# A change to a kernel

A Trainium2 kernel in raw Bass. Each change is traced through the code before it is run; then its result is given, and at the end why.

## The inputs

From the reference program:

~~~python
kernel_name = 'mk_prb_d2_jaxref_r8_2739e7'
~~~

The reference program's inputs, by name, type and shape:

~~~text
L0_attn_hidden_states: float32 [4, 512, 256]
L0_attn_w_qkv: float32 [768, 256]
L0_attn_b_qkv: float32 [768]
L0_attn_w_out: float32 [256, 256]
L0_attn_b_out: float32 [256]
L0_ffn_gate_weight: float32 [16, 256]
L0_ffn_w_gate: float32 [16, 256, 176]
L0_ffn_w_up: float32 [16, 256, 176]
L0_ffn_w_down: float32 [16, 176, 256]
L0_ffn_ws_gate: float32 [256, 352]
L0_ffn_ws_up: float32 [256, 352]
L0_ffn_ws_down: float32 [352, 256]
L1_attn_w_qkv: float32 [384, 256]
L1_attn_b_qkv: float32 [384]
L1_attn_w_out: float32 [256, 256]
L1_attn_b_out: float32 [256]
L1_ffn_W1: float32 [7, 256, 256]
L1_ffn_Wg: float32 [7, 256, 256]
L1_ffn_W2: float32 [7, 256, 256]
L1_ffn_Ws1: float32 [256, 256]
L1_ffn_Wsg: float32 [256, 256]
L1_ffn_Ws2: float32 [256, 256]
L1_ffn_gate_w: float32 [256, 7]
L1_ffn_gate_b: float32 [7]
L1_ffn_biases: float32 [7]
~~~

## The kernel

This version passes the check below. Parts that the changes do not touch are left out, as marked.

~~~python
import concourse.bass as bass
from concourse import mybir
from contextlib import ExitStack
P = 128
B, S, H = 4, 512, 256
T = B * S
TT = T // P
KH = H // P
QT = S // P
E0, TOP0, F0, FS0 = 16, 4, 176, 352
E1, TOP1, F1 = 7, 3, 256
NE, TOP, F = (E0, E1), (TOP0, TOP1), (F0, F1)
NPAIR = tuple(-(-(T * k // P + e - 1) // 2) for e, k in zip(NE, TOP))
PAD = 4 * P
ROWS = tuple(-(-2 * n * P // PAD) * PAD for n in NPAIR)
HX = H + 2
WD = 2 * KH * P + H
# ... lines 18 to 21 left out
NCH1 = (E1 + 1) * KH
NFS0, NFS1 = 3, F1 // P
NG, R, HD = 8, 4, 8
EPS = 1e-5
AW0 = KH * 3 * H + KH * H + KH * E0
AW1 = KH * (H + 2 * NG * HD) + KH * H + KH * (E1 + 1)
NJ = T // P
CF0 = P + 1 + E0 * E0 + E1 * E1 + R
CF = CF0 + 2 * P + 16 + 80 + NJ + TT + 4 + 1
AWA = AW1 - KH * H
SBUF0 = 16512
BF = 6 + 3 + 2 * E1 + 2 * H
def program(nc, x_in, aw0_in, aw1_in, ws0_in, moe0_in, moe1_in, pad_in, const_in, bias_in, out):
    f32, f32r = mybir.dt.float32, mybir.dt.float32r
    ALU, ACT, AX = mybir.AluOpType, mybir.ActivationFunctionType, mybir.AxisListType
    ctx = ExitStack()
    with ctx:
# ... lines 39 to 41 left out
        def sem(name):
            return ctx.enter_context(nc.semaphore(name))
        SM, M = 4096, 6688
        x = place("x", 0, [P, TT, H])
        const = place("const", SM, [P, CF])
        bias = place("bias", SM + 832, [P, BF])
# ... lines 48 to 67 left out
        raw0 = place("raw0", stg0, [P, AW0])
        raw1 = [place("raw1_a", M + 40576, [P, AWA]), place("raw1_b", M + 40576 + AWA, [P, AW1 - AWA])]
# ... lines 70 to 82 left out
        ws_raw = place("ws_raw", M, [P, NFS0, WD])
        w_shared = [[place(f"wsh0_{f}", work0 + 2 * WD * f, [P, 2, WD], f32r) for f in range(NFS0)],
                    [place(f"wsh1_{f}", c, [P, 2, WD], f32r) for f, c in enumerate((xt1 + 8192, on1 + 4104))]]
        stage0 = place("stage0", stg0, [P, 3, WR0])
        stage1 = place("stage1", M + 34912, [P, 4, WD])
# ... lines 88 to 91 left out
        xb = [place(f"xb{l}", a, [P, 2, 2, HX]) for l, (a, c) in enumerate(two)]
# ... lines 93 to 99 left out
        yg = [[place(f"yg{l}_{b}", c, [P, TOP[l], QT, H]) for b, c in enumerate(at)] for l, at in
# ... lines 101 to 106 left out
        psum = ctx.enter_context(nc.psum_tensor("psum", [P, 8, 512], f32))
        ident = const[:, 0:P]
        low = [const[:, P + 1:P + 1 + E0 * E0], const[:, P + 1 + E0 * E0:CF0 - R]]
        max_rows = const[:, CF0 - R:CF0]
        before, ones = const[:, CF0:CF0 + P], const[:, CF0 + P:CF0 + 2 * P]
# ... lines 112 to 141 left out
        (w0_hi, w0_lo), _ = attention_weights(0, AW0, 3 * H, E0)
        (w1_hi, w1_lo), _ = attention_weights(1, AW1, H + 2 * NG * HD, E1 + 1)
# ... lines 144 to 154 left out
        qc, kc = tr(KH, 3, S), tr(3, S)
        qs = [tr(S) for _ in range(2)]
        km = [tr(R, S) for _ in range(4)]
        mz = tr(QT, P)
        qm_both = place("qm", on1 + 4104, [P, 2, S], f32r)
        qm = [qm_both[:, n, :] for n in range(2)]
# ... lines 161 to 163 left out
        ot = tf(S)
        mx = tf(2, QT * R)
        rec = tf(QT * R)
        lt = [place("lt0", rt0 + 5088, [P, B, S]), work_f1[:, 1536:1536 + T].rearrange("p (b t) -> p b t", b=B)]
        s_x, s_c = [sem(f"s_xin{b}") for b in range(B)], sem("s_c")
        s_lt, s_lx, s_zero, s_nm = (sem(n) for n in ("s_lt", "s_lx", "s_zero", "s_nm"))
        s_raw, s_split, s_wh = sem("s_raw"), sem("s_split"), sem("s_wh")
        s_dve, s_xb, s_ve, s_rt = sem("s_dve"), sem("s_xb"), sem("s_ve"), sem("s_rt")
        s_xn, s_xnT, s_xh, s_xl = sem("s_xn"), sem("s_xnT"), sem("s_xh"), sem("s_xl")
# ... lines 173 to 177 left out
        f_gu, f_s, f_h, f_hi, f_lo, f_dn, f_y = (sem(n) for n in ("f_gu", "f_s", "f_h", "f_hi", "f_lo", "f_dn", "f_y"))
        s_out = sem("s_out")
        m_mask, m_pre, m_tot, m_slot = (sem(n) for n in ("m_mask", "m_pre", "m_tot", "m_slot"))
        m_init, m_dc, m_scat = sem("m_init"), sem("m_dc"), sem("m_scat")
        m_ws, m_wsh, m_wsl = sem("m_ws"), sem("m_wsh"), sem("m_wsl")
        w_raw, w_hi, w_pool, w_dve = [sem(f"w_raw{i}") for i in range(3)], sem("w_hi"), sem("w_pool"), sem("w_dve")
        m_raw, m_whi, m_wlo, m_ps = [sem(f"m_raw{i}") for i in range(4)], sem("m_whi"), sem("m_wlo"), sem("m_ps")
        m_xb, m_st = ([sem(f"{n}{i}") for i in range(2)] for n in ("m_xb", "m_st"))
        m_ix, m_tx, m_xh, m_xl = (sem(n) for n in ("m_ix", "m_tx", "m_xh", "m_xl"))
        m_u, m_sg, m_h, m_pad = sem("m_u"), sem("m_sg"), sem("m_h"), sem("m_pad")
        m_th, m_hh, m_hl, m_d, m_y = (sem(n) for n in ("m_th", "m_hh", "m_hl", "m_d", "m_y"))
        m_yg, m_fin = [sem(f"m_yg{b}") for b in range(B)], sem("m_fin")
        def pairs(l, n):
            return n + l * NPAIR[0]
        def pairs_by_two(l, step, n):
            return step * (n + l * (NPAIR[0] // 2))
        def tiles(l, n):
            return n + l * B * NFS0
        def batches(l, n):
            return n + l * B
        def layers(l, n):
            return n + l
        def scattered(l, n):
            return n + l * 16 * TT * TOP0
# ... lines 202 to 205 left out
        b_pj, b_kv, b_hi, b_lo, b_vt, b_va = (sem(n) for n in ("b_pj", "b_kv", "b_hi", "b_lo", "b_vt", "b_va"))
        b_qd, b_kd, b_sn, b_mx = (sem(n) for n in ("b_qd", "b_kd", "b_sn", "b_mx"))
        b_m1, b_m2, b_mt, b_qm, b_st, b_ex = (sem(n) for n in ("b_m1", "b_m2", "b_mt", "b_qm", "b_st", "b_ex"))
        b_km = sem("b_km")
        b_pv, b_ot, b_ox, b_rc, b_on, b_nt = (sem(n) for n in ("b_pv", "b_ot", "b_ox", "b_rc", "b_on", "b_nt"))
        b_nh, b_nl, b_o, b_y = (sem(n) for n in ("b_nh", "b_nl", "b_o", "b_y"))
        xg = [nc.dram_tensor(f"xg{l}", (ROWS[l], HX), f32, kind="Internal").ap() for l in range(2)]
        yk = [nc.dram_tensor(f"yk{l}", (TOP[l] * T + PAD, H), f32, kind="Internal").ap() for l in range(2)]
        block = ctx.enter_context(nc.Block())
        SPLIT_A0, SPLIT_A1 = 1, 3
        BY_DVE = (5, 6, 7, 8, 10, 12, 14, 15)
        def low_ready(engine, e):
            if e in BY_DVE:
                engine.wait_ge(w_dve, BY_DVE.index(e) + 1)
            else:
                engine.wait_ge(w_pool, sum(n not in BY_DVE for n in range(e + 1)))
        def expert0(e):
            return wexp[0][:, e * WE0:(e + 1) * WE0]
        def xt_bank(layer, b, k):
            return ((0, 2), (3, 0), (6, 7), (4, 5))[b][k] if layer == 1 else 2 * b + k
        def routes(b, s):
# ... lines 227 to 343 stand in the diff
            nc.gpsimd.memset(zero[:, 1:2], -0.5).then_inc(s_zero, 1)
            pool.wait_ge(s_zero, 2)
            def high(o, i):
                return nc.gpsimd.tensor_tensor(o, i, zero[:, 0:1].broadcast_to([P, i.shape[1]]), ALU.add)
            def root(layer, b):
                pool.wait_ge(s_ve, layer * B + b + 1)
                nc.gpsimd.tensor_tensor(rs[:, 2, b * QT:(b + 1) * QT], rs[:, 0, b * QT:(b + 1) * QT],
                                        zero[:, 1:2].broadcast_to([P, QT]), ALU.pow).then_inc(s_rt, 1)
# ... lines 352 to 357 left out
            def dispatch(l, n):
                k, t = n // TT, n % TT
                if n == 0:
                    pool.wait_ge(m_slot, layers(l, 1))
                    pool.wait_ge(m_init, 2 * 16)
                    pool.wait_ge(s_xn, (l + 1) * TT)
                if t == 0:
                    if k:
                        pool.wait_ge(m_scat, scattered(l, 16 * TT * k))
                    def column(n):
                        return xn[l][:, :, H + n:H + n + 1].rearrange("p t o -> p (t o)")
                    nc.gpsimd.tensor_tensor(column(0), token, choice[:, k:k + 1].broadcast_to([P, TT]), ALU.add).then_inc(m_dc, 1)
# ... lines 370 to 372 left out
                nc.gpsimd.indirect_dma_start(xg[l], bass.IndirectOffsetOnAxis(ap=slot[l][:, at:at + 1], axis=0),
                                             xn[l][:, t, :], None).then_inc(m_scat, 16)
            def results(l, j):
                pool.wait_ge(m_ix, pairs(l, j + 1))
# ... lines 377 to 403 left out
            more = {0: (13,)}
# ... lines 405 to 440 left out
        def _(pe):
# ... lines 442 to 445 left out
            def tokens_t(layer, b):
                pe.wait_ge(s_xn, layer * TT + (b + 1) * QT)
                for k in range(KH):
                    for t in range(QT):
                        ins = nc.tensor.transpose(psum[:, xt_bank(layer, b, k), t * P:(t + 1) * P],
                                                  xn[layer][:, b * QT + t, k * P:(k + 1) * P], ident)
                    ins.then_inc(s_xnT, 1)
# ... lines 453 to 458 left out
            def logits_by_token(layer):
                pe.wait_ge(s_lt, (layer + 1) * B)
                for b in range(B):
                    for t in range(QT):
                        ins = nc.tensor.transpose(psum[:, 4 + b, t * P:(t + 1) * P], lt[layer][:, b, t * P:(t + 1) * P],
                                                  ident)
                ins.then_inc(s_lx, 1)
            def to_tokens(bank, y_hi, y_lo, w_hi, w_lo, first, last):
                for t in range(QT):
                    tok = slice(t * P, (t + 1) * P)
# ... lines 469 to 479 stand in the diff
                    pe.wait_ge(f_h, tiles(l, j - 1))
                tok = slice(k * S, (k + 1) * S)
                for c in range(2):
# ... lines 483 to 487 left out
            def shared_down(l, j, nf):
                k, f = j // nf, j % nf
                pe.wait_ge(f_lo, tiles(l, j + 1))
                if k >= 1 and f == 0:
                    pe.wait_ge(f_y, batches(l, k))
                to_tokens(6, hs_hi[l][:, j % 4, :], hs_lo[l][:, j % 4, :], w_shared[l][f][:, 0, WC:WD], w_shared[l][f][:, 1, WC:WD],
                          f == 0, f == nf - 1).then_inc(f_dn, 1)
            def pair_t(l, j):
                pe.wait_ge(m_xb[j % 2], pairs_by_two(l, 16, j // 2 + 1))
                if j >= 1:
                    pe.wait_ge(m_xl, pairs(l, j))
# ... lines 499 to 502 left out
                ins.then_inc(m_tx, 1)
            def pair_up(l, j, off):
                width = 2 * F[l]
                pe.wait_ge(m_xl, pairs(l, j + 1))
                if j >= 2:
                    pe.wait_ge(m_h, pairs(l, j - 1))
# ... lines 509 to 627 left out
            pe.wait_ge(s_split, SPLIT_A0)
            for b in range(B):
                pe.wait_ge(s_xl, 2 * b + 2)
# ... lines 631 to 634 left out
            shared_up(0, 1, NFS0)
            pe.wait_ge(s_lc, 1)
            for j in range(B * NFS0):
# ... lines 638 to 644 stand in the diff
            pe.wait_ge(m_tot, layers(0, 1))
            project0(4, 6, 0, 4)
            pe.wait_ge(f_y, batches(0, B))
# ... lines 648 to 657 left out
            pe.wait_ge(m_y, pairs(0, NPAIR[0]))
            NP, NQ = NG * QT * R, NG * QT
            def project(n, b1, o):
                for i in range(KH):
                    ins = mm3(o, w1_hi[0][:, i, n * P:(n + 1) * P], w1_lo[0][:, i, n * P:(n + 1) * P],
                              xt_hi[1][:, i, bass.ts(b1, S)], xt_lo[1][:, i, bass.ts(b1, S)], i == 0, i == KH - 1)
                ins.then_inc(b_pj, 1)
            def values_by_key(o):
                for t in range(QT):
# ... lines 667 to 676 stand in the diff
                if g >= 1 or i >= 2:
                    pe.wait_ge(b_ex, b * (2 * NQ) + (g * 2 * QT + i - 1))
                for r in (2 * h, 2 * h + 1):
                    ins = nc.tensor.matmul(psum[:, 3 + 2 * h + r % 2, :], km[g % 4][:, r, t * P:(t + 1) * P],
                                           qm[g % 2], start=True, stop=True)
                ins.then_inc(b_st, 1)
            def values(b, g, t):
                pe.wait_ge(b_ex, b * (2 * NQ) + ((g * QT + t) * 2 + 2))
                if t == 0 and g >= 1:
                    pe.wait_ge(b_ot, b * NG + g)
                if t == 0 and g % NG == 0:
                    pe.wait_ge(b_va, b + (g // NG + 1))
                for r in range(R):
                    ins = nc.tensor.matmul(psum[32 * r:32 * r + 32, 7, :], va[:, t, g % NG, :], pt[t % 2][:, r, :],
                                           start=(t == 0), stop=(t == QT - 1), tile_position=(0, 32 * r))
# ... lines 692 to 708 stand in the diff
                turn = turns(s, following)
                for i in range(QT * R):
                    if i == 0:
                        if front:
                            pe.wait_ge(b_kd, b * (NG * R * 16) + (s + 1) * R * 16)
# ... lines 714 to 749 stand in the diff
                    values(b, s - 1, QT - 2)
                    values(b, s - 1, QT - 1)
            def sequence(b, last):
                for s in range(2, NG + (1 if last else 2)):
                    stage(b, s, last)
                if last:
                    pe.wait_ge(b_on, b * NG + NG)
                    outputs_t(b, NG - 1)
            def sum_results(b, bank):
                pe.wait_ge(m_yg[b], 16 * TOP0)
# ... lines 760 to 765 left out
            tokens_t(1, 0)
            sum_results(2, 6)
            pe.wait_ge(s_split, SPLIT_A1)
            pe.wait_ge(s_xl, 2 * B + 2)
            project(2, 0, psum[:, 0, :])
            project(0, 0, psum[:, 2, :])
            pe.wait_ge(s_ve, B + 2)
            sum_results(3, 4)
# ... lines 774 to 785 stand in the diff
            logits_by_token(1)
            pe.wait_ge(s_lc, 2)
            stage(0, 1, False)
# ... lines 789 to 792 left out
            pe.wait_ge(b_on, B * NG + 1)
            for b in range(B):
                for k in range(KH):
# ... lines 796 to 798 left out
                    ins.then_inc(b_nt, 1)
# ... lines 800 to 806 left out
            def after_outputs(bank):
                pe.wait_ge(b_y, bank // 2 + 1)
            routed(1, after_outputs)
            pe.wait_ge(m_wlo, NCH1)
            pe.wait_ge(m_h, pairs(1, NPAIR[1]))
            shared_up(1, 0, NFS1)
            shared_up(1, 1, NFS1)
            pe.wait_ge(m_y, pairs(1, NPAIR[1]))
# ... lines 815 to 819 left out
        def _(act):
# ... lines 821 to 826 left out
            def normalised(layer, b):
                act.wait_ge(s_nm, layer * B + b + 1)
                for t in range(b * QT, (b + 1) * QT):
                    nc.scalar.activation(xn[layer][:, t, 0:H], x[:, t, :], ACT.Identity, scale=rs[:, 4, t:t + 1],
                                         bias=rs[:, 7, t:t + 1]).then_inc(s_xn, 1)
# ... lines 832 to 969 left out
            def compact(n, b1, o, at):
                act.wait_ge(b_pj, b1 * 3 + (at + 1))
                if not (isinstance(b1, int) and b1 == 0):
                    if n < 2:
                        act.wait_ge(b_qd, b1 * (NG * 16) - (1 - n) * (NG // 2) * 16)
                    else:
                        act.wait_ge(b_kd, b1 * (NG * R * 16))
                if n < 2:
                    for i in range(2):
                        ins = nc.scalar.activation(qc[:, n, i, :], o, ACT.Identity, bias=bq1[:, n:n + 1])
                    ins.then_inc(b_hi, 1)
                else:
                    nc.scalar.activation(kv[:], o, ACT.Identity, bias=bq1[:, 2:3]).then_inc(b_kv, 1)
                    for i in (0, 2):
                        ins = nc.scalar.activation(kc[:, i, :], o, ACT.Identity, bias=bq1[:, 2:3])
                    ins.then_inc(b_hi, 1)
            def outputs(b, g):
# ... lines 987 to 989 left out
                copy(ot[:], psum[:, 7, :]).then_inc(b_ot, 1)
            def stage(b, s, last):
                back, following = s >= 1, not last and s >= 1
                if s >= 2:
                    outputs(b, s - 2)
                for t in range(QT):
                    if isinstance(b, int) and (b, s, t) == (0, 2, 1):
                        gating_exp(E1, 2, TT)
                    if back:
                        g = s - 1
                        for h in range(2):
                            act.wait_ge(b_st, b * (2 * NG * QT) + ((g * QT + t) * 2 + h + 1))
                            if g * QT + t >= 2:
                                act.wait_ge(b_pv, b * (NG * QT) + (g * QT + t - 1))
# ... lines 1004 to 1010 stand in the diff
            high_parts(1, 0)
            normalised(1, 1)
            compact(2, 0, psum[:, 0, :], 0)
# ... lines 1014 to 1020 stand in the diff
            for b in range(B):
                logits(1, b, psum[:, 4 + b, :])
            stage(0, 1, False)
            for s in range(2, NG + 2):
                stage(0, s, False)
# ... lines 1026 to 1030 left out
            def weights_high(n):
                act.wait_ge(m_raw[n % 4], 16 * (n // 4 + 1))
# ... lines 1033 to 1038 left out
                copy(o, stage1[:, n % 4, :]).then_inc(m_whi, 1)
            act.wait_ge(m_scat, scattered(1, 16 * TT * TOP1))
            for n in range(2 * B):
                act.wait_ge(b_nt, n + 1)
                b, k = n // KH, n % KH
                copy(on_hi[:, k, b * S:(b + 1) * S], psum[:, n, :]).then_inc(b_nh, 1)
# ... lines 1045 to 1053 left out
        def _(dve):
# ... lines 1055 to 1069 left out
            def root(layer, b):
                tiles = slice(b * QT, (b + 1) * QT)
                ve, r0, t1, rstd = (rs[:, i, tiles] for i in (0, 2, 3, 4))
                dve.wait_ge(s_rt, layer * B + b + 1)
                then(v.tensor_tensor(t1, r0, r0, ALU.mult))
                then(v.tensor_tensor(t1, t1, ve, ALU.mult))
                then(v.tensor_scalar(t1, t1, -0.5, 1.5, ALU.mult, ALU.add))
                then(v.tensor_tensor(rstd, r0, t1, ALU.mult))
                v.scalar_tensor_tensor(out=rs[:, 7, tiles], in0=mv[:, tiles, 0], scalar=-1.0, in1=rstd,
                                       op0=ALU.mult, op1=ALU.mult).then_inc(s_nm, 1)
            def low_parts(layer, b):
                for k in range(KH):
                    dve.wait_ge(s_xh, layer * 2 * B + b * KH + k + 1)
                    tok = slice(b * S, (b + 1) * S)
                    v.tensor_tensor(xt_lo[layer][:, k, tok], psum[:, xt_bank(layer, b, k), :], xt_hi[layer][:, k, tok].bitcast(f32),
                                    ALU.subtract).then_inc(s_xl, 1)
# ... lines 1086 to 1097 left out
            def note(ins):
                done[0] += 1
                ins.then_inc(s_dve, 1)
# ... lines 1101 to 1108 left out
            def mask_steps(l):
# ... lines 1110 to 1136 left out
                note(v.tensor_copy(fi[:], i8[:, :, 0:k]))
                yield
                noted()
                note(v.tensor_tensor(oh[:].rearrange("p t k e -> p (t k) e"),
                                     fi[:].rearrange("p t k -> p (t k)").unsqueeze(2).broadcast_to([P, TT * k, e]),
                                     numbers[:, 0:e].unsqueeze(1).broadcast_to([P, TT * k, e]), ALU.is_equal))
                yield
# ... lines 1144 to 1157 stand in the diff
                p, fi, oh, tmp, base = pr[:, :, 0:e], q["fi"], q["oh"], q["tmp"], q["base"]
                scan = q["scan0"], q["scan1"]
                cnt, nblk, first_block = scan[0][:, 24, :], small[:, 0:e], small[:, 16:16 + e]
# ... lines 1161 to 1289 left out
            def combine1(b):
                dve.wait_ge(f_y, batches(1, b + 1))
# ... lines 1292 to 1303 left out
            for b in range(B):
                dve.wait_ge(s_x[b], 16)
# ... lines 1306 to 1312 left out
            v.tensor_tensor(awr[0][:, AW0:2 * AW0], raw0[:], awr[0][:, 0:AW0].bitcast(f32),
                            ALU.subtract).then_inc(s_split, 1)
            low_parts(0, 2)
            low_parts(0, B - 1)
            take_logits(0, E0)
            exponents(0)
            to_mask, to_slots = mask_steps(0), slot_steps(0)
            def routing0(j, half):
                if j < 6:
# ... lines 1322 to 1328 stand in the diff
            dve.wait_ge(s_xb, 1)
            shared(0, NFS0, routing0)
            for _ in to_slots:
                pass
            dve.wait_ge(f_y, batches(0, B))
            dve.wait_ge(s_c, 32)
# ... lines 1335 to 1340 left out
            def attention0(b, last):
                for t in range(QT):
                    dve.wait_ge(a_sc, b * QT + (t + 1))
                    v.reduce_max(sm[:, 0, t:t + 1], psum[:, t, :], AX.X).then_inc(a_m, 1)
# ... lines 1345 to 1383 left out
            dve.wait_ge(m_scat, scattered(0, 16 * TT * TOP0))
# ... lines 1385 to 1402 left out
            NP = NG * QT * R
            def compact(n, b1, o, at):
                dve.wait_ge(b_hi, b1 * 3 + (at + 1))
                if n < 2:
                    v.scalar_tensor_tensor(out=qc[:, n, 2, :], in0=o, scalar=bq1[:, n:n + 1],
                                           in1=qc[:, n, 0, :].bitcast(f32), op0=ALU.add, op1=ALU.subtract).then_inc(b_lo, 1)
                else:
                    v.tensor_tensor(kc[:, 1, :], kv[:], kc[:, 0, :].bitcast(f32), ALU.subtract).then_inc(b_lo, 1)
            def values_by_key(b1, o):
                dve.wait_ge(b_vt, b1 + 1)
                v.tensor_copy(va[:, :, :, 0:HD], o.rearrange("p (t c) -> p t c", c=P)[:, :, 64:128]
# ... lines 1414 to 1420 stand in the diff
                                o[:, :, 0:HD].rearrange("p (t r) d -> p t r d", r=R),
                                rec[:].rearrange("p (t r) -> p t r", r=R).unsqueeze(3).broadcast_to([P, QT, R, HD]),
                                ALU.mult).then_inc(b_on, 1)
            def stage(b, s, last, early={}):
                front, following = not (last and s == NG), not last and s >= 1
                turn = turns(s, following)
                first = isinstance(b, int) and b == 0
                for i in range(QT * R):
                    if i in early:
                        early[i]()
# ... lines 1431 to 1448 stand in the diff
                    dve.wait_ge(b_mx, b * NP + (s + 1) * QT * R)
                    if s >= 1:
                        dve.wait_ge(b_mt, b * NG + s)
                    m = mx[:, s % 2, :].rearrange("p (t r) -> p t r", r=R)
                    z = mz[:, :, 24 * R:26 * R].rearrange("p t (r n) -> p t r n", n=2)
                    v.tensor_scalar(z[:, :, :, 0], m, -1.0, None, ALU.mult).then_inc(b_m1, 1)
# ... lines 1455 to 1472 stand in the diff
                stage(0, s, False)
            for _ in to_slots1:
                pass
                pass
            for b in range(1, B - 1):
                for s in range(2, NG + 2):
                    stage(b, s, False)
# ... lines 1480 to 1482 left out
            dve.wait_ge(m_scat, scattered(1, 16 * TT * TOP1))
# ... lines 1484 to 1494 left out
            def all_results():
                for b in range(B):
                    for _ in combine1(b):
                        yield
                    v.memset(rs[:, 7, b:b + 1], 0.0).then_inc(m_fin, 1)
# ... lines 1500 to 1507 left out
def kernel(**inputs):
# ... lines 1509 to 1543 left out
    const = zeros(P, CF)
# ... lines 1545 to 1560 left out
    bias = np.concatenate([columns(a["L0_attn_b_qkv"]), columns(a["L1_attn_b_qkv"]),
# ... lines 1562 to 1569 left out
    for name, value in host.items():
        arrays[f"in_{name}"] = np.ascontiguousarray(value)
        args.append(nc.dram_tensor(f"in_{name}", value.shape, mybir.dt.float32, kind="ExternalInput").ap())
    args.append(nc.dram_tensor("out_0", (T, H), mybir.dt.float32, kind="ExternalOutput").ap())
# ... lines 1574 to 1576 left out
~~~

## The check

Each version is built for the chip and then run in the instruction-level simulator with its race detector on. The run must end, and the outputs must be finite and agree with the reference within bounds. A version can fail by a data race, a semaphore race, a deadlock, NaN or inf, wrong values, a read of memory that it has not written, or a refusal by the build. The simulator fills memory that was never written with NaN and refuses most reads of bytes that still belong to an earlier tile.

## Change 1, to the kernel above

~~~diff
--- before.py
+++ after.py
@@ -227,117 +227,15 @@
             return isinstance(b, int) and b == 0 and s == NG
         def turns(s, following):
             never = QT * R
-            if s == NG + 1:
-                return {"maxima": 1, "project": never, "values": 4, "outputs": 14}
-            if following and NG - 3 <= s < NG:
-                return {"maxima": 1, "project": 13, "values": never, "outputs": 11}
-            return {"maxima": 1, "project": never, "values": never, "outputs": 14}
-        @block.sync
-        def _(sp):
-            for b in range(B):
-                sp.dma_start(x[:, b * QT:(b + 1) * QT, :],
-                             x_in[b * S:(b + 1) * S, :].rearrange("(p t) h -> p t h", t=QT)).then_inc(s_x[b], 16)
-            sp.dma_start(const[:], const_in).then_inc(s_c, 16)
-            sp.dma_start(bias[:], bias_in).then_inc(s_c, 16)
-            sp.dma_start(raw0[:], aw0_in).then_inc(s_raw, 16)
-            sp.dma_start(ws_raw[:], ws0_in.rearrange("(f p) c -> p f c", p=P)).then_inc(m_ws, 16)
-            sp.wait_ge(s_split, SPLIT_A0)
-            for l in range(2):
-                n = ROWS[l] // PAD
-                sp.dma_start(xg[l].rearrange("(n p) h -> n p h", p=PAD),
-                             pad_in[l * PAD:(l + 1) * PAD, :].unsqueeze(0).broadcast_to([n, PAD, HX])).then_inc(m_init, 16)
-            def load_expert(e):
-                if e >= 3:
-                    low_ready(sp, e - 3)
-                sp.dma_start(stage0[:, e % 3, :], moe0_in[e * P:(e + 1) * P, :]).then_inc(w_raw[e % 3], 16)
-            def load_pair(l, j):
-                if j >= 2:
-                    sp.wait_ge(m_tx, pairs(l, j - 1))
-                    sp.wait_ge(m_ix, pairs(l, j - 1))
-                sp.dma_start(xb[l][:, j % 2], xg[l][j * 2 * P:(j + 1) * 2 * P, :].rearrange("(n p) h -> p n h", p=P)
-                             ).then_inc(m_xb[j % 2], 16)
-            def load_results(l, b, k):
-                r = k * T + b * S
-                sp.dma_start(yg[l][b][:, k], yk[l][r:r + S, :].rearrange("(p t) h -> p t h", t=QT)).then_inc(m_yg[b], 16)
-            for e in range(8):
-                load_expert(e)
-            sp.wait_ge(m_scat, scattered(0, 16 * TT * TOP0))
-            load_pair(0, 0)
-            load_pair(0, 1)
-            for e in range(8, 11):
-                load_expert(e)
-            more = {2: (11, 12), 3: (13,), 4: (14,), 5: (15,)}
-            for j in range(2, NPAIR[0]):
-                load_pair(0, j)
-                for e in more.get(j, ()):
-                    load_expert(e)
-                if j == 12:
-                    low_ready(sp, 13)
-                    low_ready(sp, E0 - 1)
-                    sp.dma_start(raw1[0][:], aw1_in[:, 0:AWA]).then_inc(s_raw, 16)
-                    sp.dma_start(raw1[1][:], aw1_in[:, AWA:AW1]).then_inc(s_raw, 16)
-            sp.wait_ge(s_split, SPLIT_A1)
-            for i in range(2):
-                sp.wait_ge(m_st[i], pairs_by_two(0, 32, NPAIR[0] // 2))
-            for b in range(B):
-                load_results(0, b, 0)
-                load_results(0, b, 1)
-            def stack_keys(u):
-                b, g = u // NG, u % NG
-                if g == 0:
-                    sp.wait_ge(b_lo, 3 * b + (2 if b else 1))
-                if u:
-                    sp.wait_ge(b_kd, u * R * 16)
-                if u < 4:
-                    sp.wait_ge(b_km, u + 3)
-                else:
-                    sp.wait_ge(b_st, 2 * QT * (u - 3))
-                for r in range(R):
-                    sp.dma_start(km[u % 4][24 * r:24 * r + 24, r, :].bitcast(f32),
-                                 kc[g * HD:(g + 1) * HD].bitcast(f32)).then_inc(b_kd, 16)
-            def stack_queries(u):
-                b, g = u // NG, u % NG
-                if g % 4 == 0:
-                    sp.wait_ge(b_lo, 3 * b + (3 if g else 1 if b else 2))
-                if u:
-                    sp.wait_ge(b_qd, u * 16)
-                if u >= 2:
-                    sp.wait_ge(b_qm, u - 1)
-                else:
-                    sp.wait_ge(b_km, u + 1)
-                sp.dma_start(qs[u % 2][0:24 * R, :].bitcast(f32),
-                             qc[g % 4 * 32:g % 4 * 32 + 32, g // 4].bitcast(f32)).then_inc(b_qd, 16)
-            for u in range(B * NG):
-                stack_keys(u)
-                stack_queries(u)
-            def load_weights(n):
-                if n >= 4:
-                    sp.wait_ge(m_wlo, n - 3)
-                sp.dma_start(stage1[:, n % 4, :], moe1_in[n * P:(n + 1) * P, :]).then_inc(m_raw[n % 4], 16)
-            for n in range(4):
-                load_weights(n)
-            sp.wait_ge(m_scat, scattered(1, 16 * TT * TOP1))
-            sp.wait_ge(b_nt, 2 * B)
-            load_pair(1, 0)
-            load_pair(1, 1)
-            for n in range(4, 10):
-                load_weights(n)
-            for j in range(2, NPAIR[1]):
-                load_pair(1, j)
-                for n in (2 * j + 6, 2 * j + 7):
-                    if n < NCH1:
-                        load_weights(n)
-            for i in range(2):
-                sp.wait_ge(m_st[i], pairs_by_two(1, 32, len(range(i, NPAIR[1], 2))))
-            for b in range(B):
-                for k in range(TOP1):
-                    load_results(1, b, k)
-            for b in range(B):
-                sp.wait_ge(f_y, batches(1, b + 1))
-                sp.wait_ge(m_fin, b + 1)
-                sp.dma_start(out[b * S:(b + 1) * S, :].rearrange("(p t) h -> p t h", t=QT),
-                             x[:, b * QT:(b + 1) * QT, :]).then_inc(s_out, 16)
-            sp.wait_ge(s_out, 16 * B)
+            return {"maxima": 0, "outputs": 7, "values": 4 if s == NG + 1 else never,
+                    "project": 13 if following and NG - 3 <= s < NG else never}
+        ring, read = {}, []
+        def next_bank(engine, use, reader, value):
+            if len(read) >= 3:
+                engine.wait_ge(*read[-3])
+            ring[use] = psum[:, (len(read) + 1) % 3, :]
+            read.append((reader, value))
+            return ring[use]
         @block.gpsimd
         def _(pool):
             nc.gpsimd.memset(zero[:, 0:1], 0.0).then_inc(s_zero, 1)
@@ -469,11 +367,11 @@
                     ins = mm3(psum[:, bank + t // 2, (t % 2) * H:(t % 2 + 1) * H], y_hi[:, tok], y_lo[:, tok],
                               w_hi, w_lo, first and t % 2 == 0, last and t % 2 == 1)
                 return ins
-            def prefix(l, bank):
+            def prefix(l, o):
                 pe.wait_ge(m_mask, layers(l, 1))
                 m, n = rt[l]["mask"][:].rearrange("p t e -> p (t e)"), TT * NE[l]
-                nc.tensor.matmul(psum[:, bank, 0:n], before, m, start=True, stop=True)
-                nc.tensor.matmul(psum[:, bank, 256:256 + n], ones, m, start=True, stop=True).then_inc(m_pre, 1)
+                nc.tensor.matmul(o[:, 0:n], before, m, start=True, stop=True)
+                nc.tensor.matmul(o[:, 256:256 + n], ones, m, start=True, stop=True).then_inc(m_pre, 1)
             def shared_up(l, j, nf):
                 k, f = j // nf, j % nf
                 if j >= 2:
@@ -638,7 +536,7 @@
                 if j + 2 < B * NFS0:
                     shared_up(0, j + 2, NFS0)
                 if j == 6:
-                    prefix(0, 4)
+                    prefix(0, psum[:, 4, :])
                 shared_down(0, j, NFS0)
             pe.wait_ge(f_h, tiles(0, B * NFS0))
             project0(0, 4, 0, 0)
@@ -667,10 +565,9 @@
                     ins = nc.tensor.transpose(o[:, t * P:(t + 1) * P], kv[:, t * P:(t + 1) * P], ident)
                 ins.then_inc(b_vt, 1)
             def scores(b, g, i):
-                if not (isinstance(b, int) and b * NG + g == 0 and i < 2):
-                    pe.wait_ge(b_mx, b * NP + (g * QT * R + i - 1))
+                n = b * NP + g * QT * R + i
                 t, r = i // R, i % R
-                nc.tensor.matmul(psum[:, 1 + i % 2, :], qs[g % 2][:, t * P:(t + 1) * P],
+                nc.tensor.matmul(next_bank(pe, ("scores", n), b_mx, n + 1), qs[g % 2][:, t * P:(t + 1) * P],
                                  km[g % 4][:, r, :], start=True, stop=True).then_inc(b_sn, 1)
             def scores_t(b, g, i):
                 t, h = i // 2, i % 2
@@ -692,17 +589,18 @@
                 ins.then_inc(b_pv, 1)
             def outputs_t(b, g):
                 pe.wait_ge(b_ot, b * NG + (g + 1))
+                o = next_bank(pe, ("outputs", b * NG + g), b_on, b * NG + g + 2)
                 for t in range(QT):
-                    ins = nc.tensor.transpose(psum[:, 0, t * P:(t + 1) * P], ot[:, t * P:(t + 1) * P], ident)
+                    ins = nc.tensor.transpose(o[:, t * P:(t + 1) * P], ot[:, t * P:(t + 1) * P], ident)
                 ins.then_inc(b_ox, 1)
             def maxima_t(b, g):
                 pe.wait_ge(b_m2, b * NG + (g + 1))
+                o = next_bank(pe, ("maxima", b * NG + g), b_qm, b * NG + g + 1)
                 for t in range(QT):
-                    ins = nc.tensor.transpose(psum[:, 0, t * P:(t + 1) * P],
-                                              mz[:, t].bitcast(f32), ident)
+                    ins = nc.tensor.transpose(o[:, t * P:(t + 1) * P], mz[:, t].bitcast(f32), ident)
                 ins.then_inc(b_mt, 1)
-            TRANSPOSED = (3, 4, 6, 7, 10, 11, 13, 15)
-            VALUED = (8, 12)
+            TRANSPOSED = (4, 6, 7, 8, 12, 13, 15, 15)
+            VALUED = (9, 14)
             def stage(b, s, last, early={}):
                 front, back = not (last and s == NG), s >= 1
                 following = not last and s >= 1
@@ -714,36 +612,28 @@
                             pe.wait_ge(b_qd, b * (NG * 16) + (s + 1) * 16)
                     if front:
                         scores(b, s, i)
-                    if i in (0, 2) and s >= 2:
-                        values(b, s - 2, QT - 2 + i // 2)
                     if i == turn["maxima"] and back:
-                        if s == 2:
-                            pe.wait_ge(b_on, b * NG + 1)
-                        if not last and s in (NG - 2, NG - 1, NG):
-                            pe.wait_ge(b_lo, b * 3 + (s - (NG - 2) + 4))
-                        elif s >= 3:
-                            pe.wait_ge(b_on, b * NG + (s - 1))
                         maxima_t(b, s - 1)
                     if i == TRANSPOSED[0] and back:
                         pe.wait_ge(b_qm, b * NG + s)
                     if back:
-                        if i in TRANSPOSED:
-                            scores_t(b, s - 1, TRANSPOSED.index(i))
+                        for n in range(2 * QT):
+                            if TRANSPOSED[n] == i:
+                                scores_t(b, s - 1, n)
                         if i in VALUED:
                             values(b, s - 1, VALUED.index(i))
+                    if i == 2 and s >= 2:
+                        values(b, s - 2, QT - 2)
+                        values(b, s - 2, QT - 1)
+                    if i == turn["outputs"] and s >= 2:
+                        outputs_t(b, s - 2)
                     if i == turn["project"]:
-                        pe.wait_ge(b_on, b * NG + s)
-                        project((0, 2, 1)[s - (NG - 3)], b + 1, psum[:, 0, :])
-                    if s == NG + 1 and i == turn["values"]:
-                        values_by_key(psum[:, 0, :])
-                    if i == turn["outputs"] and s >= 2:
-                        if s == NG + 1:
-                            pe.wait_ge(b_va, b + 2)
-                        if routes(b, s):
-                            pe.wait_ge(m_tot, layers(1, 1))
-                        outputs_t(b, s - 2)
+                        n = b * 3 + s - (NG - 3) + 4
+                        project((0, 2, 1)[s - (NG - 3)], b + 1, next_bank(pe, ("projection", n), b_lo, n))
+                    if i == turn["values"]:
+                        values_by_key(next_bank(pe, ("values", b + 1), b_va, b + 2))
                     if routes(b, s) and i == 12:
-                        prefix(1, 0)
+                        prefix(1, next_bank(pe, "totals", m_tot, layers(1, 1)))
                     if s == 0 and i in early:
                         early[i]()
                 if not front:
@@ -774,12 +664,12 @@
             pe.wait_ge(b_hi, 1)
             tokens_t(1, 1)
             def last_projection():
-                pe.wait_ge(s_xl, 2 * B + 4)
-                project(1, 0, psum[:, 0, :])
-                pe.wait_ge(b_kv, 1)
+                project(1, 0, psum[:, 3, :])
+            def first_values():
+                pe.wait_ge(b_lo, 3)
                 values_by_key(psum[:, 3, :])
-            stage(0, 0, False, {3: last_projection, 7: lambda: tokens_t(1, 2), 11: lambda: tokens_t(1, 3)})
-            pe.wait_ge(b_lo, 3)
+            stage(0, 0, False, {1: lambda: pe.wait_ge(s_xl, 2 * B + 4), 3: last_projection, 7: lambda: tokens_t(1, 2),
+                                11: lambda: tokens_t(1, 3), 12: first_values})
             pe.wait_ge(s_xl, 2 * B + 8)
             for b in range(B):
                 logits(1, b, psum[:, 4 + b, :])
@@ -1004,7 +894,7 @@
                             nc.scalar.activation(pt[t % 2][:, 2 * h:2 * h + 2, :], psum[:, 3 + 2 * h:5 + 2 * h, :],
                                                  ACT.Exp, scale=float(HD) ** -0.5).then_inc(b_ex, 1)
                     if t == 2 and following and NG - 3 <= s < NG:
-                        compact((0, 2, 1)[s - (NG - 3)], b + 1, psum[:, 0, :], s - (NG - 3))
+                        compact((0, 2, 1)[s - (NG - 3)], b + 1, ring["projection", b * 3 + s - (NG - 3) + 4], s - (NG - 3))
                 if last and s == NG:
                     outputs(b, s - 1)
             normalised(1, 0)
@@ -1014,7 +904,7 @@
             compact(0, 0, psum[:, 2, :], 1)
             high_parts(1, 1)
             normalised(1, 2)
-            compact(1, 0, psum[:, 0, :], 2)
+            compact(1, 0, psum[:, 3, :], 2)
             high_parts(1, 2)
             normalised(1, 3)
             high_parts(1, 3)
@@ -1144,14 +1034,14 @@
                 noted()
                 v.reduce_sum(mask[:], oh[:].rearrange("p t k e -> p t e k"), AX.X).then_inc(m_mask, 1)
                 yield
-            def place_totals(l, bank):
+            def place_totals(l, o):
                 e, q = NE[l], rt[l]
                 note(v.memset(q["scan0"][:], 0.0))
                 note(v.memset(q["scan1"][:], 0.0))
                 noted()
                 dve.wait_ge(m_pre, layers(l, 1))
-                note(v.tensor_copy(q["scan0"][:, 9:25, :], psum[:, bank, 256:256 + TT * e].rearrange("p (t e) -> p t e", e=e)))
-                v.tensor_copy(q["base"][:], psum[:, bank, 0:TT * e].rearrange("p (t e) -> p t e", e=e)).then_inc(m_tot, 1)
+                note(v.tensor_copy(q["scan0"][:, 9:25, :], o[:, 256:256 + TT * e].rearrange("p (t e) -> p t e", e=e)))
+                v.tensor_copy(q["base"][:], o[:, 0:TT * e].rearrange("p (t e) -> p t e", e=e)).then_inc(m_tot, 1)
                 dve.wait_ge(m_tot, layers(l, 1))
             def slot_steps(l):
                 e, k, q, nb = NE[l], TOP[l], rt[l], 2 * NPAIR[l]
@@ -1322,7 +1212,7 @@
                     for _ in range(4):
                         next(to_mask, None)
                 if j == 7 and half == 0:
-                    place_totals(0, 4)
+                    place_totals(0, psum[:, 4, :])
                 if j >= 7:
                     for _ in range(3):
                         next(to_slots, None)
@@ -1414,7 +1304,7 @@
                               .rearrange("p t (g d) -> p t g d", d=HD)).then_inc(b_va, 1)
             def normalise(b, g):
                 dve.wait_ge(b_ox, b * NG + (g + 1))
-                o = psum[:, 0, :].rearrange("p (q c) -> p q c", c=32)
+                o = ring["outputs", b * NG + g].rearrange("p (q c) -> p q c", c=32)
                 v.reciprocal(rec[:].unsqueeze(2), o[:, :, HD:HD + 1]).then_inc(b_rc, 1)
                 dve.wait_ge(b_rc, b * NG + (g + 1))
                 v.tensor_tensor(on[:, bass.ts(b, QT), g * 32:(g + 1) * 32].rearrange("p t (r d) -> p t r d", d=HD),
@@ -1431,18 +1321,21 @@
                     if first and 3 <= s < NG:
                         next(to_mask1, None)
                     if routes(b, s) and i == 13:
-                        place_totals(1, 0)
+                        place_totals(1, ring["totals"])
                     if first and s > NG:
                         next(to_slots1, None)
                     if i == turn["maxima"] + 1 and s >= 1:
                         dve.wait_ge(b_mt, b * NG + s)
-                        v.tensor_tensor(qm[(s - 1) % 2], psum[:, 0, :], qs[(s - 1) % 2].bitcast(f32),
+                        v.tensor_tensor(qm[(s - 1) % 2], ring["maxima", b * NG + s - 1], qs[(s - 1) % 2].bitcast(f32),
                                         ALU.add).then_inc(b_qm, 1)
+                    if i == turn["project"] + 2:
+                        compact((0, 2, 1)[s - (NG - 3)], b + 1, ring["projection", b * 3 + s - (NG - 3) + 4], s - (NG - 3))
                     if front:
-                        dve.wait_ge(b_sn, b * NP + (s * QT * R + i + 1))
-                        v.reduce_max(mx[:, s % 2, i:i + 1], psum[:, 1 + i % 2, :], AX.X).then_inc(b_mx, 1)
+                        n = b * NP + s * QT * R + i
+                        dve.wait_ge(b_sn, n + 1)
+                        v.reduce_max(mx[:, s % 2, i:i + 1], ring["scores", n], AX.X).then_inc(b_mx, 1)
                     if s == NG + 1 and i == turn["values"] + 1:
-                        values_by_key(b + 1, psum[:, 0, :])
+                        values_by_key(b + 1, ring["values", b + 1])
                     if i == turn["outputs"] + 1 and s >= 2:
                         normalise(b, s - 2)
                 if front:
@@ -1455,18 +1348,16 @@
                     dve.wait_ge(b_m1, b * NG + (s + 1))
                     v.scalar_tensor_tensor(out=z[:, :, :, 1], in0=m, scalar=-1.0, in1=z[:, :, :, 0].bitcast(f32),
                                            op0=ALU.mult, op1=ALU.subtract).then_inc(b_m2, 1)
-                if following and NG - 3 <= s < NG:
-                    compact((0, 2, 1)[s - (NG - 3)], b + 1, psum[:, 0, :], s - (NG - 3))
             compact(2, 0, psum[:, 0, :], 0)
             compact(0, 0, psum[:, 2, :], 1)
             clear()
             v.memset(rec[:], 0.0).then_inc(b_on, 1)
             to_mask1, to_slots1 = mask_steps(1), slot_steps(1)
             stage(0, 0, False, {1: lambda: low_parts(1, 1), 2: lambda: combine0(2, 6), 3: lambda: moments(1, 2),
-                                4: lambda: root(1, 2), 5: lambda: values_by_key(0, psum[:, 3, :]),
+                                4: lambda: root(1, 2),
                                 6: lambda: combine0(3, 4), 7: lambda: moments(1, 3), 8: lambda: root(1, 3),
-                                9: lambda: compact(1, 0, psum[:, 0, :], 2), 10: lambda: low_parts(1, 2),
-                                13: lambda: low_parts(1, 3)})
+                                9: lambda: compact(1, 0, psum[:, 3, :], 2), 10: lambda: low_parts(1, 2),
+                                13: lambda: low_parts(1, 3), 14: lambda: values_by_key(0, psum[:, 3, :])})
             take_logits(1, E1)
             exponents(1)
             for s in range(1, NG + 2):
~~~

### Trace

1. The hunks, in the diff's order.
 - Old 227 to 343: the `turns` table is rewritten. `ring`, `read` and `next_bank` are added over PSUM banks 0 to 2. Every line from `@block.sync` through `sp.wait_ge(s_out, 16 * B)` carries a minus sign.
 - `prefix`: takes an operand `o` instead of a bank; `prefix(0, psum[:, 4, :])`.
 - `scores`, `outputs_t`, `maxima_t`: banks come from `next_bank`; `TRANSPOSED` and `VALUED` are new.
 - PE `stage`: waits on `b_on`, `b_lo`, `b_va`, `m_tot` move into `next_bank`.
 - Early PE work: `last_projection` goes to bank 3; `first_values` is added.
 - ACT: `compact` reads `ring` or bank 3.
 - DVE: `place_totals` takes an operand `o` instead of a bank (`psum[:, 4, :]` or `ring["totals"]`); the changed lines of `normalise`, `stage`, `compact` and `values_by_key` read `ring` or bank 3.

2. Bank rotation. `next_bank` returns `(len(read) + 1) % 3`. Scores 0, 1, 2 get banks 1, 2, 0; score 3 gets bank 1 and first waits on `read[-3]`, which is `(b_mx, 1)`, the reduction of score 0. For an outputs entry the value is `b * NG + g + 2`; the `rec` memset gives `b_on` 1 and each normalise adds one, so normalise 0 gives 2. That matches. A middle trip, s = 3: score, then `maxima_t(b, 2)` at i = 0 with value `b_qm` 3, which the DVE reaches at i = 1. The counts close.

3. Do the first three uses of banks 1, 2, 0 meet older readers? Bank 2 held `project(0, 0, psum[:, 2, :])` and bank 0 held `project(2, 0, psum[:, 0, :])`, then `xt_bank(1, 1, 1)` = 0. The early entry at i = 1 waits `s_xl` for 2B + 4, so the low parts of tokens 1 are done before score 2 takes bank 0. Score 0 waits `b_qd`, whose only printed DMA, `stack_queries(0)`, followed `b_lo` 2, so both compacts were over. That closing line sat in `stack_queries`, inside the removed block, so the removal must be followed.

4. Bank 3 early. `project(1, 0, psum[:, 3, :])` comes after the i = 1 wait, so bank 3 of `xt_bank(1, 1, 0)` has been read. `first_values` waits `b_lo` 3, the DVE compact of that bank, and DVE `values_by_key(0, psum[:, 3, :])` at 14 follows it. Closed by `pe.wait_ge(b_lo, 3)`.

5. Are `ring` keys present when ACT and DVE are traced? PE stands before both in the file. A DVE read `ring["projection", n]` happens at i = 15 (`13 + 2`) only for s in 5, 6, 7, where PE enters it at 13. For `project` = 16 the test `i == 18` is never met. `ring["values", b + 1]` is entered at i = 4 of s = 9 and read at 5. `ring["totals"]` is entered at 12 and read at 13. The names agree.

6. ACT order at t = 2: the compact needs `b_pj` from PE i = 13. Score transposes 4 and 5 are issued at 12 and 13, before the project line, and 6 and 7 at 15. ACT exponentials of t = 2 therefore need nothing after the project. No cycle shows there.

7. Was the sync block moved? The first hunk's header is `-227,117 +227,15`: 15 new lines are three of context, nine added and three of context. The next hunk is `-469 +367`, an offset of -102, exactly the net loss. The last hunk is `-1455,18 +1348,16`. No hunk adds a `dma_start`, a `load_pair` or an `@block.sync`. The block is gone, not moved.

8. Which waits lose their producer? The removed lines include `.then_inc(s_x[b], 16)`, `.then_inc(s_c, 16)` twice, `.then_inc(s_raw, 16)`, `m_ws`, `m_init`, `w_raw`, `m_xb`, `m_yg`, `b_kd`, `b_qd`, `m_raw` and `s_out`. The waits stay:
 - DVE: `for b in range(B): dve.wait_ge(s_x[b], 16)`; `dve.wait_ge(s_c, 32)`.
 - Pool: `pool.wait_ge(m_init, 2 * 16)`.
 - PE: `pe.wait_ge(m_xb[j % 2], ...)`, `pe.wait_ge(b_kd, ...)`, `pe.wait_ge(m_yg[b], 16 * TOP0)`.
 - ACT: `act.wait_ge(m_raw[n % 4], ...)`.

9. Could another engine supply `s_x`? The one printed DMA off the sync queue is Pool's `indirect_dma_start`, which increments `m_scat`. In the passing code the sync block gives each `s_x[b]` exactly the 16 that is waited for. Some lines of the other engines are left out, but the diff leaves them unchanged, and no printed line of them loads `x`.

10. First trip by hand. DVE reaches `dve.wait_ge(s_x[0], 16)` with the semaphore at 0; the printed program holds nothing that raises it. Behind it on that queue stands the split of `raw0` that increments `s_split`. PE stops at `pe.wait_ge(s_split, SPLIT_A0)`, value 1, which needs that DVE instruction. Pool finishes two memsets; its `root` would wait `s_ve`, whose statistics need `x`, and `dispatch` would wait `m_init`. ACT `normalised` waits `s_nm`, which DVE `root` raises. All four stand still.

11. Could a read of unwritten bytes come first? `x`, `const`, `raw0` are unwritten, but the printed first uses stand behind `s_x`, `s_split`, `s_xl`. What ACT does at its start is left out. `out` is also never written, but the run does not get that far. The Trainium skill names an unsatisfiable set of semaphore waits as a usual cause of a kernel hang.

12. Weighing. The bank ring appears sound on its counts. The removal of the whole sync program is met first and on every schedule: `dve.wait_ge(s_x[b], 16)` at b = 0 has no printed increment left. A refusal by the build for unused inputs or a NaN on an unseen ACT line is possible but less likely. The forecast is a hang.

Verdict before the run: it deadlocks (chance of passing: 2 in 100).

### Result

The version deadlocked.

~~~text
DeadlockException: Deadlock detected!
simulate(): machine quiescent with 36 timeline(s) still parked — deadlock:
  core 0 I-1190: parked on SemWait { wait: SyncWait { sync_type: semaphore, id: 104, ant_name: Some("s_c"), wait_mode: sem_ge_imm, wait_value: Some(32), wait_reg: None }, receive_overhead_ns: 12 }
  core 0 I-15184: parked on SemWait { wait: SyncWait { sync_type: semaphore, id: 108, ant_name: Some("s_nm"), wait_mode: sem_ge_imm, wait_value: Some(1), wait_reg: None }, receive_overhead_ns: 8 }
  core 0 I-157: parked on SemWait { wait: SyncWait { sync_type: semaphore, id: 114, ant_name: Some("s_ve"), wait_mode: sem_ge_imm, wait_value: Some(1), wait_reg: None }, receive_overhead_ns: 35 }
[cut]
~~~

## Trying a fix

Steps 7, 8 and 10 found this fault. The printed waits, `s_c` for 32, `s_nm` for 1 and `s_ve` for 1, belong to that stall; the rest of the 36 timelines is cut. The deleted `@block.sync` program must return whole, beside the new bank ring.

~~~diff
--- before.py
+++ after.py
@@ -237,4 +237,110 @@
             read.append((reader, value))
             return ring[use]
+        @block.sync
+        def _(sp):
+            for b in range(B):
+                sp.dma_start(x[:, b * QT:(b + 1) * QT, :],
+                             x_in[b * S:(b + 1) * S, :].rearrange("(p t) h -> p t h", t=QT)).then_inc(s_x[b], 16)
+            sp.dma_start(const[:], const_in).then_inc(s_c, 16)
+            sp.dma_start(bias[:], bias_in).then_inc(s_c, 16)
+            sp.dma_start(raw0[:], aw0_in).then_inc(s_raw, 16)
+            sp.dma_start(ws_raw[:], ws0_in.rearrange("(f p) c -> p f c", p=P)).then_inc(m_ws, 16)
+            sp.wait_ge(s_split, SPLIT_A0)
+            for l in range(2):
+                n = ROWS[l] // PAD
+                sp.dma_start(xg[l].rearrange("(n p) h -> n p h", p=PAD),
+                             pad_in[l * PAD:(l + 1) * PAD, :].unsqueeze(0).broadcast_to([n, PAD, HX])).then_inc(m_init, 16)
+            def load_expert(e):
+                if e >= 3:
+                    low_ready(sp, e - 3)
+                sp.dma_start(stage0[:, e % 3, :], moe0_in[e * P:(e + 1) * P, :]).then_inc(w_raw[e % 3], 16)
+            def load_pair(l, j):
+                if j >= 2:
+                    sp.wait_ge(m_tx, pairs(l, j - 1))
+                    sp.wait_ge(m_ix, pairs(l, j - 1))
+                sp.dma_start(xb[l][:, j % 2], xg[l][j * 2 * P:(j + 1) * 2 * P, :].rearrange("(n p) h -> p n h", p=P)
+                             ).then_inc(m_xb[j % 2], 16)
+            def load_results(l, b, k):
+                r = k * T + b * S
+                sp.dma_start(yg[l][b][:, k], yk[l][r:r + S, :].rearrange("(p t) h -> p t h", t=QT)).then_inc(m_yg[b], 16)
+            for e in range(8):
+                load_expert(e)
+            sp.wait_ge(m_scat, scattered(0, 16 * TT * TOP0))
+            load_pair(0, 0)
+            load_pair(0, 1)
+            for e in range(8, 11):
+                load_expert(e)
+            more = {2: (11, 12), 3: (13,), 4: (14,), 5: (15,)}
+            for j in range(2, NPAIR[0]):
+                load_pair(0, j)
+                for e in more.get(j, ()):
+                    load_expert(e)
+                if j == 12:
+                    low_ready(sp, 13)
+                    low_ready(sp, E0 - 1)
+                    sp.dma_start(raw1[0][:], aw1_in[:, 0:AWA]).then_inc(s_raw, 16)
+                    sp.dma_start(raw1[1][:], aw1_in[:, AWA:AW1]).then_inc(s_raw, 16)
+            sp.wait_ge(s_split, SPLIT_A1)
+            for i in range(2):
+                sp.wait_ge(m_st[i], pairs_by_two(0, 32, NPAIR[0] // 2))
+            for b in range(B):
+                load_results(0, b, 0)
+                load_results(0, b, 1)
+            def stack_keys(u):
+                b, g = u // NG, u % NG
+                if g == 0:
+                    sp.wait_ge(b_lo, 3 * b + (2 if b else 1))
+                if u:
+                    sp.wait_ge(b_kd, u * R * 16)
+                if u < 4:
+                    sp.wait_ge(b_km, u + 3)
+                else:
+                    sp.wait_ge(b_st, 2 * QT * (u - 3))
+                for r in range(R):
+                    sp.dma_start(km[u % 4][24 * r:24 * r + 24, r, :].bitcast(f32),
+                                 kc[g * HD:(g + 1) * HD].bitcast(f32)).then_inc(b_kd, 16)
+            def stack_queries(u):
+                b, g = u // NG, u % NG
+                if g % 4 == 0:
+                    sp.wait_ge(b_lo, 3 * b + (3 if g else 1 if b else 2))
+                if u:
+                    sp.wait_ge(b_qd, u * 16)
+                if u >= 2:
+                    sp.wait_ge(b_qm, u - 1)
+                else:
+                    sp.wait_ge(b_km, u + 1)
+                sp.dma_start(qs[u % 2][0:24 * R, :].bitcast(f32),
+                             qc[g % 4 * 32:g % 4 * 32 + 32, g // 4].bitcast(f32)).then_inc(b_qd, 16)
+            for u in range(B * NG):
+                stack_keys(u)
+                stack_queries(u)
+            def load_weights(n):
+                if n >= 4:
+                    sp.wait_ge(m_wlo, n - 3)
+                sp.dma_start(stage1[:, n % 4, :], moe1_in[n * P:(n + 1) * P, :]).then_inc(m_raw[n % 4], 16)
+            for n in range(4):
+                load_weights(n)
+            sp.wait_ge(m_scat, scattered(1, 16 * TT * TOP1))
+            sp.wait_ge(b_nt, 2 * B)
+            load_pair(1, 0)
+            load_pair(1, 1)
+            for n in range(4, 10):
+                load_weights(n)
+            for j in range(2, NPAIR[1]):
+                load_pair(1, j)
+                for n in (2 * j + 6, 2 * j + 7):
+                    if n < NCH1:
+                        load_weights(n)
+            for i in range(2):
+                sp.wait_ge(m_st[i], pairs_by_two(1, 32, len(range(i, NPAIR[1], 2))))
+            for b in range(B):
+                for k in range(TOP1):
+                    load_results(1, b, k)
+            for b in range(B):
+                sp.wait_ge(f_y, batches(1, b + 1))
+                sp.wait_ge(m_fin, b + 1)
+                sp.dma_start(out[b * S:(b + 1) * S, :].rearrange("(p t) h -> p t h", t=QT),
+                             x[:, b * QT:(b + 1) * QT, :]).then_inc(s_out, 16)
+            sp.wait_ge(s_out, 16 * B)
         @block.gpsimd
         def _(pool):
~~~

The restored program supplies the input loads, later reloads and output stores, and its `b_lo`, `b_qm` and `b_st` waits still match the order of the new trips. `next_bank` and the new tables stay. The risk is a second fault that the early hang hid: a bank of the ring reused before its reader, or a cycle at the compact of i = 15. The printed counts close, so a pass is likely. Chance of passing: 85 in 100.

The patched version passed the check.

The pass confirms that the missing sync program was the fault and that its old waits fit the new order of the trips in the simulator; the patched version was not run on a chip. The patch cures the fault. It restores the block line for line and adds no wait that the kernel lacked before the change. It gives up nothing of the bank ring, the new tables or the move to bank 3, and no other printed place needs mending.

## Why change 1 failed

The rule that decides the case comes from the code and the message: a `wait_ge` whose count no remaining increment can reach never ends. Before the change the `@block.sync` program stood beside the other engines' programs and supplied these counts. A chip would likely hang too; the Trainium skill's page on debugging hangs lists an unsatisfiable set of semaphore waits as a usual cause (not run).

The trace in hindsight. The forecast of a hang was right. Step 7 decided it, by counting the hunk headers and finding that "The block is gone, not moved"; steps 8 and 10 followed the orphaned waits.

Step 10's "PE stops at `pe.wait_ge(s_split, SPLIT_A0)`" rested on left-out PE lines before that wait. The message shows a timeline on `s_c`, which may well be PE stopped earlier, but no engine is named. DVE's stop at `s_x` is not among the timelines shown.

The patched version passed with the ring, the bank 3 reuse and the trace order of the keys in place, which bears out the conclusions of steps 2 to 6 for the simulator. Step 11's doubt about an earlier unwritten read is settled by the reported deadlock.

To carry over. When a diff rewrites a table next to an engine's program, check from the hunk headers whether a large removed block reappears, and list each semaphore whose increments went with it against the waits that remain.
